# Ordering of the third-level Winograd operand sums on the vector queue of the conditional-LoRA and adapter kernel

A Trainium2 kernel in Tile, reviewed for correctness before it was run.

## The reference

~~~python
import numpy as np
import jax
import jax.numpy as jnp
def _softmax(x, axis=-1):
    return jax.nn.softmax(x, axis=axis)
def _gelu(x):
    return jax.nn.gelu(x, approximate=True)
def _silu(x):
    return jax.nn.silu(x)
def _sigmoid(x):
    return jax.nn.sigmoid(x)
def _layernorm(x, axis=-1, eps=1e-05):
    m = jnp.mean(x, axis=axis, keepdims=True)
    v = jnp.var(x, axis=axis, keepdims=True)
    return (x - m) / jnp.sqrt(v + eps)
def _scatter_add(tgt, idx, src, axis=0):
    return tgt.at[idx].add(src)
def _segment_sum(src, seg, n):
    return jax.ops.segment_sum(src, seg, n)
kernel_name = 'mk_cond_resid_d2_seqx_r4_52c477'
def setup_inputs(seed: int=0):
    np.random.seed(seed)
    _w = jnp.asarray
    def _rec_inputs():
        import jax
        import jax.numpy as jnp
        _rk = jax.random.key(seed)
        x = -0.000125 + 0.9999 * jax.random.normal(jax.random.fold_in(_rk, 1), (8, 256, 1024), jnp.float32)
        _lenS = 256 - jax.random.randint(jax.random.fold_in(_rk, 7), (8,), 0, max(1, 256 // 4) + 1, jnp.int32)
        _lenS2 = 256 - jax.random.randint(jax.random.fold_in(_rk, 8), (8,), 0, max(1, 256 // 4) + 1, jnp.int32)
        itok_B_0_7 = jax.random.randint(jax.random.fold_in(_rk, 11), (8,), 0, 8, jnp.int32)
        itok_B_0_15 = jax.random.randint(jax.random.fold_in(_rk, 12), (8,), 0, 16, jnp.int32)
        return (x, itok_B_0_7, itok_B_0_15)
    x, itok_B_0_7, itok_B_0_15 = _rec_inputs()
    def _L0_cond_setup():
        import jax, jax.numpy as jnp
        import numpy as np
        TOP_K = 2
        LANG_BIAS = 5.0
        SCALING = 32.0 / 16.0
        LANGUAGE_PAD_ID = -1
        key = jax.random.key(seed)
        ks = jax.random.split(key, 6)
        B, T, D, O, E, R = (4, 512, 1024, 1024, 8, 16)
        x = jax.random.normal(ks[0], (B, T, D), dtype=jnp.float32)
        language_ids = jax.random.randint(ks[1], (B,), 0, E).astype(jnp.int64)
        W = jax.random.normal(ks[2], (O, D), dtype=jnp.float32) * (1.0 / np.sqrt(D))
        Wr = jax.random.normal(ks[3], (E, D), dtype=jnp.float32) * (1.0 / np.sqrt(D))
        A = jax.random.normal(ks[4], (E, R, D), dtype=jnp.float32) * (1.0 / np.sqrt(D))
        Bm = jax.random.normal(ks[5], (O, R), dtype=jnp.float32) * 0.0
        Bm = jnp.broadcast_to(Bm, (E, O, R)) + jax.random.normal(ks[5], (E, O, R), dtype=jnp.float32) * 0.02
        return {'x': x, 'language_ids': language_ids, 'W': W, 'Wr': Wr, 'A': A, 'B': Bm}
    _L0_cond_all = _L0_cond_setup()
    _L0_cond_in = {k: v for k, v in _L0_cond_all.items() if k in ('W', 'Wr', 'A', 'B')}
    del _L0_cond_all
    def _L1_cond_setup():
        import jax, jax.numpy as jnp
        import numpy as np
        MAX_LORAS = 16
        IN, OUT = (1024, 1024)
        B, S = (8, 512)
        key = jax.random.key(seed)
        k1, k2, k3 = jax.random.split(key, 3)
        x = jax.random.normal(k1, (B, S, IN), dtype=jnp.float32)
        adapter_ids = jax.random.randint(k2, (B,), 0, MAX_LORAS)
        weight = jax.random.normal(k3, (MAX_LORAS, OUT, IN), dtype=jnp.float32) * 0.02
        return {'x': x, 'adapter_ids': adapter_ids, 'weight': weight}
    _L1_cond_all = _L1_cond_setup()
    _L1_cond_in = {k: v for k, v in _L1_cond_all.items() if k in ('weight',)}
    del _L1_cond_all
    return {'x': x, 'itok_B_0_7': itok_B_0_7, 'itok_B_0_15': itok_B_0_15, 'L0_cond_W': _L0_cond_in['W'], 'L0_cond_Wr': _L0_cond_in['Wr'], 'L0_cond_A': _L0_cond_in['A'], 'L0_cond_B': _L0_cond_in['B'], 'L1_cond_weight': _L1_cond_in['weight']}
def reference(x, itok_B_0_7, itok_B_0_15, L0_cond_W, L0_cond_Wr, L0_cond_A, L0_cond_B, L1_cond_weight):
    import jax
    import jax.numpy as jnp
    def _L0_cond_ref(x, language_ids, W, Wr, A, B):
        import jax, jax.numpy as jnp
        import numpy as np
        TOP_K = 2
        LANG_BIAS = 5.0
        SCALING = 32.0 / 16.0
        LANGUAGE_PAD_ID = -1
        base = jnp.einsum('btd,od->bto', x, W)
        E = Wr.shape[0]
        logits = jnp.einsum('btd,ed->bte', x.astype(jnp.float32), Wr.astype(jnp.float32))
        expert_targets = language_ids
        valid = expert_targets >= 0
        tgt = jnp.where(valid, expert_targets, 0)
        bias = jax.nn.one_hot(tgt, E, dtype=logits.dtype) * LANG_BIAS
        bias = jnp.where(valid[:, None], bias, 0.0)
        logits = logits + bias[:, None, :]
        topw, topi = jax.lax.top_k(logits, TOP_K)
        weights = jax.nn.softmax(topw, axis=-1)
        gates = jnp.sum(jax.nn.one_hot(topi, E, dtype=weights.dtype) * weights[..., None], axis=-2)
        gates = gates.astype(x.dtype)
        h = jnp.einsum('btd,erd->bter', x, A)
        lora_out = jnp.einsum('bter,bte,eor->bto', h, gates, B)
        return base + SCALING * lora_out
    def _L1_cond_ref(x, adapter_ids, weight):
        import jax, jax.numpy as jnp
        import numpy as np
        MAX_LORAS = 16
        IN, OUT = (1024, 1024)
        B, S = (8, 512)
        w = weight[adapter_ids]
        return jnp.einsum('bsi,boi->bso', x, w)
    x = x + _L0_cond_ref(x, itok_B_0_7, L0_cond_W, L0_cond_Wr, L0_cond_A, L0_cond_B)
    x = x + _L1_cond_ref(x, itok_B_0_15, L1_cond_weight)
    return x
_drawn_inputs = setup_inputs
def setup_inputs(seed=0):
    import zlib
    import numpy as np
    out = dict(_drawn_inputs(seed))
    spreads = {}
    factors = {'L0_cond_Wr': 4.977}
    for name, (base, spread) in spreads.items():
        noise = np.random.default_rng([zlib.crc32(name.encode()), seed]).standard_normal(out[name].shape)
        drawn = base * np.exp(spread * noise) if base else spread * noise
        out[name] = jnp.asarray(drawn.astype(out[name].dtype))
    for name, factor in factors.items():
        out[name] = (out[name] * factor).astype(out[name].dtype)
    return out
~~~

## The kernel before

This version deadlocked:

~~~text
DeadlockException: Deadlock detected!
Tile r3_52_651 (needed by I-652, InstTensorTensor from kernel.py::170) is waiting for a slot of tag 'r13' of pool 'sub3' (bufs=1); all of that tag's slots are held by r1_52_641.
If the tiles on a line above must be live at the same time, raise bufs= for their tag or give some of them another tag.
  line 946, in kernel: with tile.TileContext(nc) as tc:
~~~

~~~python
from contextlib import ExitStack
import concourse.bass as bass
import concourse.tile as tile
from concourse import mybir
from concourse.bass import ts
from concourse.masks import make_identity
from concourse._compat import with_exitstack
F32 = mybir.dt.float32
I32 = mybir.dt.int32
AF = mybir.ActivationFunctionType
ALU = mybir.AluOpType
AX = mybir.AxisListType
PSUM = bass.MemoryType.PSUM
P = 128
NE = 8
LANG_BIAS = 5.0
SCALING = 2.0
NEG = -3.0e38
WARM = 6
@with_exitstack
def kernel_body(
    ctx: ExitStack,
    tc: tile.TileContext,
    xT: bass.AP,
    lang: bass.AP,
    adapt: bass.AP,
    w11T: bass.AP,
    wT: bass.AP,
    awT: bass.AP,
    bT: bass.AP,
    w1: bass.AP,
    out: bass.AP,
):
    nc = tc.nc
    D = O = 1024
    E = NE
    ER = awT.shape[2] - E
    EA = ER + E
    R = ER // E
    NB = lang.shape[1]
    NAD = w1.shape[0]
    S = 256
    KC = D // P
    KH = KC // 2
    TH = NB * S // 2
    TQ = TH // 2
    OG = O // 2
    OQ = OG // 2
    C = TH // P
    CQ = C // 2
    SH = S // 2
    const = ctx.enter_context(tc.tile_pool(name="const", bufs=1))
    blocks = ctx.enter_context(tc.tile_pool(name="blocks", bufs=1))
    sub1 = ctx.enter_context(tc.tile_pool(name="sub1", bufs=1))
    sub2 = ctx.enter_context(tc.tile_pool(name="sub2", bufs=2))
    sub3 = ctx.enter_context(tc.tile_pool(name="sub3", bufs=1))
    psum = ctx.enter_context(tc.tile_pool(name="psum", bufs=1, space=PSUM))
    IJ = ("11", "12", "21", "22")
    xb = {ij: blocks.tile([P, KH, TH], F32, name=f"x{ij}") for ij in IJ}
    yb = {ij: blocks.tile([P, KH, TH], F32, name=f"y{ij}") for ij in IJ}
    wb = {ij: blocks.tile([P, KH, OG], F32, name=f"w{ij}") for ij in IJ}
    def flat(blk):
        return blk.rearrange("p k n -> p (k n)")
    def pair(name, n):
        return psum.tile([P, 2, TQ], F32, name=name, tag=f"pair{n}")
    def single(name, n):
        return psum.tile([P, TQ], F32, name=name, tag=f"single{n}")
    def halves(pair_):
        return [pair_[:, v, :] for v in range(2)]
    def singles(name):
        return [single(f"{name}{v}", v) for v in range(2)]
    role = [0, 1, 2]
    def roles(name):
        a, x, b = role
        role[:] = [x, b, a]
        return lambda which: pair(f"{which}_{name}", dict(A=a, X=x, B=b)[which])
    def yq(ij):
        return flat(yb[ij]).rearrange("p (q m n) -> p q m n", q=4, m=2)
    def xk(k, j, c):
        return xb[f"{k // KH + 1}{j+1}"][:, k % KH, c * TQ : (c + 1) * TQ]
    aw_sb = flat(yb["12"])[:, : KC * EA].rearrange("p (k e) -> p k e", k=KC)
    hT = [flat(yb["22"])[:, j * C * ER : (j + 1) * C * ER].rearrange("p (c e) -> p c e", c=C) for j in range(2)]
    QS = P // 4
    squares = [flat(yb["22"])[:, (2 + j) * C * ER : (3 + j) * C * ER] for j in range(2)]
    small = {}
    def rtile(shape, tag):
        if tag not in small:
            n = 1
            for s in shape[1:]:
                n *= s
            at = small.get(None, KC * EA)
            small[None] = at + n
            t = flat(yb["12"])[:, at : at + n]
            small[tag] = t if len(shape) == 2 else t.rearrange("p (c e) -> p c e", c=shape[1])
        return small[tag]
    b_sb = const.tile([ER, O], F32, name="b_sb")
    ids = const.tile([1, 2, NB], I32, name="ids")
    def load_x(queue, i, j, c, k0, k1):
        queue.dma_start(
            xb[f"{i+1}{j+1}"][:, k0:k1, c * TQ : (c + 1) * TQ], xT[i, j, c, k0:k1].rearrange("k p n -> p k n")
        )
    def load_w(i, j):
        nc.sync.dma_start(wb[f"{i+1}{j+1}"], wT[2 * i + j - 1])
    def load_w11(queue, h, k0, k1):
        queue.dma_start(
            wb["11"][:, k0:k1, h * OQ : (h + 1) * OQ], w11T[h, k0:k1].rearrange("k p n -> p k n")
        )
    def load_aw(queue, k0, k1):
        queue.dma_start(aw_sb[:, k0:k1, :], awT[k0:k1].rearrange("k p e -> p k e"))
    load_w11(nc.scalar, 0, 2, 3)
    load_x(nc.sync, 0, 0, 0, 2, 3)
    load_aw(nc.scalar, 2, 4)
    load_x(nc.sync, 0, 0, 0, 3, 4)
    load_w11(nc.scalar, 0, 3, 4)
    load_x(nc.sync, 0, 0, 0, 0, 1)
    load_w11(nc.scalar, 0, 0, 2)
    load_x(nc.sync, 0, 0, 0, 1, 2)
    load_aw(nc.scalar, 0, 2)
    load_w11(nc.sync, 1, 0, 4)
    load_x(nc.sync, 0, 0, 1, 0, 2)
    load_x(nc.sync, 0, 0, 1, 2, 4)
    load_aw(nc.sync, 4, 8)
    load_x(nc.sync, 1, 0, 0, 0, 4)
    load_x(nc.sync, 1, 0, 1, 0, 4)
    load_x(nc.sync, 0, 1, 0, 0, 4)
    load_x(nc.sync, 1, 1, 0, 0, 4)
    load_x(nc.sync, 0, 1, 1, 0, 4)
    load_x(nc.sync, 1, 1, 1, 0, 4)
    load_w(0, 1)
    nc.sync.dma_start(b_sb, bT)
    load_w(1, 1)
    load_w(1, 0)
    ident = const.tile([P, P], F32, name="ident")
    make_identity(nc, ident)
    desc_i = const.tile([P, E], I32, name="desc_i")
    nc.gpsimd.iota(desc_i, pattern=[[-1, E]], base=E, channel_multiplier=0)
    ecol_i = const.tile([P, E], I32, name="ecol_i")
    nc.gpsimd.iota(ecol_i, pattern=[[1, E]], base=0, channel_multiplier=0)
    desc = const.tile([P, E], F32, name="desc")
    nc.vector.tensor_copy(desc, desc_i)
    ecol = const.tile([P, E], F32, name="ecol")
    nc.vector.tensor_copy(ecol, ecol_i)
    nc.gpsimd.dma_start(ids[:, 0, :], lang)
    nc.gpsimd.dma_start(ids[:, 1, :], adapt)
    ids_f = const.tile([1, 2 * NB], F32, name="ids_f")
    bias = const.tile([P, NB, E], F32, name="bias")
    aid_i = const.tile([1, NB], I32, name="aid_i")
    ones = const.tile([1, P], F32, name="ones")
    nc.vector.memset(ones, 1.0)
    def use_ids(wide):
        nc.vector.tensor_tensor(
            bias,
            wide.unsqueeze(2).to_broadcast([P, NB, E]),
            ecol.unsqueeze(1).to_broadcast([P, NB, E]),
            ALU.is_equal,
        )
        nc.vector.tensor_scalar(bias, bias, LANG_BIAS, None, ALU.mult)
    def use_adapter_ids():
        nc.vector.tensor_copy(ids_f, ids.rearrange("o t b -> o (t b)"))
        wrap = const.tile([1, NB], F32, name="wrap")
        nc.vector.tensor_scalar(wrap, ids_f[:, NB:], 0.0, float(NAD), ALU.is_lt, ALU.mult)
        nc.vector.tensor_tensor(wrap, ids_f[:, NB:], wrap, ALU.add)
        nc.vector.tensor_scalar(aid_i, wrap, 0.0, float(NAD - 1), ALU.max, ALU.min)
    def copy(out_, x, scale=1.0):
        if scale == 1.0:
            nc.scalar.copy(out_, x)
        else:
            nc.scalar.activation(out_, x, AF.Copy, scale=scale)
    def tt(out_, x, y, op):
        nc.vector.tensor_tensor(out_, x, y, op)
    def add(out_, x, y):
        tt(out_, x, y, ALU.add)
    def minus(out_, x, y):
        tt(out_, x, y, ALU.subtract)
    def add_identity(blk, k0=0, k1=KH):
        d = bass.AP(blk.tensor, blk.offset + k0 * (OG + P), [blk.ap[0], [OG + P, k1 - k0], [1, P]])
        add(d, d, ident.unsqueeze(1).to_broadcast([P, k1 - k0, P]))
    hg = [const.tile([ER, 4, C, QS], F32, name=f"hg{j}") for j in range(2)]
    lg = [rtile([P, C, E], f"lg{j}") for j in range(2)]
    gate8 = {}
    projected = {}
    def project(j, c, banks=None, some=range(KC), first=True, last=True):
        if first:
            projected[j, c] = banks
        ps = projected[j, c]
        for k in some:
            for r in range(CQ):
                v, u = divmod(r, 2)
                nc.tensor.matmul(
                    ps[v][:, u * EA : (u + 1) * EA],
                    lhsT=xk(k, j, c)[:, ts(r, P)],
                    rhs=aw_sb[:, k, :],
                    start=(first and k == some[0] and u == 0),
                    stop=(last and k == some[-1]),
                    skip_group_check=True,
                )
    def take(j, c):
        ps = projected[j, c]
        b0 = (2 * j + c) * (CQ // 2)
        for v in range(2):
            two = slice(c * CQ + 2 * v, c * CQ + 2 * v + 2)
            h = ps[v][:, : 2 * EA].rearrange("p (u e) -> p u e", u=2)
            add(lg[j][:, two, :], h[:, :, ER:], bias[:, b0 + v, :].unsqueeze(1).to_broadcast([P, 2, E]))
            nc.scalar.copy(hT[j][:, two, :], h[:, :, :ER])
    def first_max(src, j, n):
        m = rtile([P, C], f"m{n}")
        place = rtile([P, C, E], f"place{n}")
        first = rtile([P, C], f"first{n}")
        hot = rtile([P, C, E], f"hot{n}")
        wide = [P, C, E]
        return m, hot, [
            lambda: nc.vector.tensor_reduce(m, src, AX.X, ALU.max),
            lambda: tt(place, src, m.unsqueeze(2).to_broadcast(wide), ALU.is_equal),
            lambda: tt(place, place, desc.unsqueeze(1).to_broadcast(wide), ALU.mult),
            lambda: nc.vector.tensor_reduce(first, place, AX.X, ALU.max),
            lambda: tt(hot, place, first.unsqueeze(2).to_broadcast(wide), ALU.is_equal),
        ]
    def gating(j):
        m1, hot1, ops1 = first_max(lg[j], j, 1)
        rest = rtile([P, C, E], "rest")
        m2, hot2, ops2 = first_max(rest, j, 2)
        dm = rtile([P, C], "dm")
        ex = rtile([P, C], "ex")
        den = rtile([P, C], "den")
        g1 = rtile([P, C], "g1")
        g2 = rtile([P, C], "g2")
        wide = [P, C, E]
        def onto_h():
            h = hT[j].rearrange("p c (e r) -> p (c e) r", r=R)
            g = hot1.rearrange("p c e -> p (c e)").unsqueeze(2).to_broadcast([P, C * E, R])
            tt(h, h, g, ALU.mult)
        ops = ops1 + [
            lambda: nc.vector.scalar_tensor_tensor(rest, hot1, NEG, lg[j], ALU.mult, ALU.add)
        ] + ops2 + [
            lambda: minus(dm, m2, m1),
            lambda: nc.scalar.activation(ex, dm, AF.Exp),
            lambda: nc.vector.tensor_scalar(den, ex, 1.0, None, ALU.add),
            lambda: nc.vector.reciprocal(g1, den),
            lambda: nc.vector.tensor_scalar(g1, g1, -SCALING if j else SCALING, None, ALU.mult),
            lambda: tt(g2, g1, ex, ALU.mult),
            lambda: tt(hot1, hot1, g1.unsqueeze(2).to_broadcast(wide), ALU.mult),
            lambda: tt(hot2, hot2, g2.unsqueeze(2).to_broadcast(wide), ALU.mult),
            lambda: add(hot1, hot1, hot2),
        ]
        return [(0.26, f) for f in ops] + [(us(2 * TQ), onto_h), (us(2 * TQ), lambda: turn(j))]
    def turn(j):
        nc.vector.transpose(squares[j], hT[j].rearrange("p n (b r) -> p b n r", b=4))
        v = squares[j].rearrange("p (b n) -> p b n", b=4)
        for a in range(4):
            for b in range(4):
                nc.sync.dma_start(
                    hg[j][b * QS : (b + 1) * QS, a].rearrange("p n q -> p (n q)"), v[a * QS : (a + 1) * QS, b]
                )
    def turned(j, c):
        return hg[j][:, :, c * CQ : (c + 1) * CQ, :].rearrange("p a n q -> p n a q")
    bdiff = const.tile([ER, OG + 3 * OQ], F32, name="bdiff")
    def b_differences():
        minus(bdiff[:, :OG], b_sb[:, :OG], b_sb[:, OG:])
        for n, x in enumerate((b_sb[:, :OG], b_sb[:, OG:], bdiff[:, :OG])):
            minus(bdiff[:, OG + n * OQ : OG + (n + 1) * OQ], x[:, :OQ], x[:, OQ:])
    def b_part(rows):
        x = (b_sb[:, :OG], b_sb[:, OG:], bdiff[:, :OG])[rows]
        return x[:, :OQ], x[:, OQ:], bdiff[:, OG + rows * OQ : OG + (rows + 1) * OQ]
    now = {"pe": 0.0, "dve": 0.0}
    events = {}
    queue = []
    done = {}
    hold = [""]
    def us(n):
        return (n + 66) / 960
    def vec(t, fn, key=None):
        fn()
        now["dve"] += t
        done[key] = now["dve"] + 0.1
    def event(name, later=0.0):
        events[name] = now["pe"] + later
    def free(q):
        return max((events[w] for w in q[1]), default=0.0) if all(w in events for w in q[1]) else None
    def ahead(until):
        while now["dve"] < until:
            may = [
                (t, i)
                for i, t in enumerate(map(free, queue))
                if t is not None and t < until and queue[i][2][0] in (hold[0] or queue[i][2][0])
            ]
            ready = [i for t, i in may if t <= now["dve"]]
            if ready:
                t, _, key, fn = queue.pop(ready[0])
                vec(t, fn, key)
            elif may:
                now["dve"] = min(may)[0]
            else:
                return
    def force(key):
        if key not in done:
            n = [q[2] for q in queue].index(key)
            for q in [q for q in queue[: n + 1] if free(q) is not None]:
                queue.remove(q)
                now["dve"] = max(now["dve"], free(q))
                vec(q[0], q[3], q[2])
        assert key in done, key
        now["pe"] = max(now["pe"], done[key] + 0.1)
    def after(t, fn, key=None):
        ahead(now["pe"])
        now["dve"] = max(now["dve"], now["pe"] + 0.2)
        vec(t, fn, key)
    def block_sums(fn, out_, x, y, n, what=(), name=None):
        w = KH // n
        cut = lambda t, c: t[:, c * w : (c + 1) * w, :]
        size = out_.shape[2] * w
        return [
            (us(size), what, f"{name}{c}", lambda c=c: fn(cut(out_, c), cut(x, c), cut(y, c))) for c in range(n)
        ]
    def w_sum(fn, out_, x, y, what=(), name=None):
        return block_sums(fn, wb[out_], wb[x], wb[y], 2, what, name)
    subs = {}
    NQ = TQ // 2
    spare = lambda at, n: flat(xb["11"])[:, at : at + n]
    def third(key, leaf, lhs, rhs, place, what):
        ra = lambda i, j: lhs()[:, j, ts(i, P)]
        rb = lambda i, j: rhs()[:, i, ts(j, NQ)]
        n0, n1 = slice(0, NQ), slice(NQ, TQ)
        t, own = {}, {}
        at = {"r13": 0, "r2": P, "r4": 2 * P, "q13": 3 * P, "q2": 3 * P + NQ, "q4": 3 * P + 2 * NQ}
        me = f"{key}:L{leaf}"
        def op(name, tag, fn, x, y, what):
            width = P if name[0] == "r" else NQ
            def run():
                if place == 0:
                    t[name] = sub3.tile([P, width], F32, name=f"{name}_{key}{leaf}", tag=tag)
                elif place == 3:
                    t[name] = flat(yb["12"])[:, 2048 + at[tag] : 2048 + at[tag] + width]
                else:
                    t[name] = spare(1536 + (place - 1) * 1152 + at[tag], width)
                fn(t[name], *(t[v] if isinstance(v, str) else v() for v in (x, y)))
            return us(width), what, f"{me}.{name}", run
        A, B = (lambda i, j: lambda: ra(i, j)), (lambda i, j: lambda: rb(i, j))
        ops = [
            op("r1", "r13", add, A(1, 0), A(1, 1), what),
            op("q1", "q13", minus, B(0, 1), B(0, 0), what),
            op("r2", "r2", minus, "r1", A(0, 0), what),
            op("q2", "q2", minus, B(1, 1), "q1", what),
            op("r4", "r4", minus, A(0, 1), "r2", what),
            op("q4", "q4", minus, B(1, 0), "q2", what),
        ]
        ops3 = [
            op("r3", "r13", minus, A(0, 0), A(1, 0), (f"{me}.5",)),
            op("q3", "q13", minus, B(1, 1), B(0, 1), (f"{me}.5",)),
        ]
        def piece(n, acc=None, banks=None, fresh=False):
            if n in (1, 5):
                own[n] = (single(f"P{n}_{key}{leaf}", n // 5) if banks is None else banks[n // 5])[:, n0]
            for x in {3: ("r4",), 4: ("q4",), 5: ("r1", "q1"), 6: ("r2", "q2", "P1"), 7: ("r3", "q3", "P6")}.get(n, ()):
                force(f"{me}.{x}")
            out_, l, r = {
                1: lambda: (own[1], ra(0, 0), rb(0, 0)),
                2: lambda: (acc[:, 0, n0], ra(0, 1), rb(1, 0)),
                3: lambda: (acc[:, 0, n1], t["r4"], rb(1, 1)),
                4: lambda: (acc[:, 1, n0], ra(1, 1), t["q4"]),
                5: lambda: (own[5], t["r1"], t["q1"]),
                6: lambda: (own[1], t["r2"], t["q2"]),
                7: lambda: (own[1], t["r3"], t["q3"]),
            }[n]()
            nc.tensor.matmul(out_, lhsT=l, rhs=r, start=(n in (1, 5) or fresh and n in (2, 4)), stop=True, skip_group_check=True)
            now["pe"] += 0.432
            event(f"{me}.{n}", 0.2)
        def take(n, dest, base=None, sub=False):
            cut = lambda v: {1: v[:, 0, n0], 6: v[:, 0, n1], 5: v[:, :, n1]}[n]
            if n == 7:
                cut = lambda v: v[:, 1, :].rearrange("p (j n) -> p j n", j=2)
            src = own[5 if n == 5 else 1]
            if n in (5, 7):
                src = src.unsqueeze(1).to_broadcast([P, 2, NQ])
            evict(NQ if n in (1, 6) else TQ, cut(dest), src, None if base is None else cut(base), f"{me}.P{n}", sub)
        return ops, ops3, piece, take
    def make_subs(key, w, x, leaves=(), what=(), last=(), place=0, early=False):
        before = (f"{last}:P7",) if last else ()
        leaf2 = what + ((f"{last}:L2.7",) if last else ())
        def a(i, j):
            return wb[w][:, 2 * j : 2 * j + 2, i * OQ : (i + 1) * OQ]
        def b(i, j):
            return xb[x][:, 2 * i : 2 * i + 2, j * TQ : (j + 1) * TQ]
        t = {}
        def op(name, fn, x, y, what):
            pool = sub2 if name[1] == "2" else sub1
            width = OQ if name[0] == "s" else TQ
            def run():
                if place and name[1] == "1":
                    at = 0 if name[0] == "s" else 512
                    t[name] = spare(at, 2 * width).rearrange("p (k n) -> p k n", k=2)
                else:
                    t[name] = pool.tile([P, 2, width], F32, name=f"{name}_{key}", tag=name)
                fn(t[name], *(t[v] if isinstance(v, str) else v for v in (x, y)))
            return us(2 * width), what, f"{key}.{name}", run
        late = [
            (us(2 * OQ), (f"{key}:P6",), f"{key}.s4", lambda: minus(t["s2"], a(0, 1), t["s2"])),
            (us(2 * TQ), (f"{key}:P6",), f"{key}.t4", lambda: minus(t["t2"], b(1, 0), t["t2"])),
        ]
        deep = {}
        if 2 in leaves:
            deep[2] = third(key, 2, lambda: a(0, 1), lambda: b(1, 0), 0, leaf2)
        if 3 in leaves:
            deep[3] = third(key, 3, lambda: t["s2"], lambda: b(1, 1), 1, (f"{key}:P6",))
        if 4 in leaves:
            deep[4] = third(key, 4, lambda: a(1, 1), lambda: t["t2"], 3 if early else 2, (f"{key}:P6",))
        subs[key] = (a, b, t, late, deep)
        return [
            op("s1", add, a(1, 0), a(1, 1), what),
            op("t1", minus, b(0, 1), b(0, 0), what),
            op("s2", minus, "s1", a(0, 0), what),
            op("t2", minus, b(1, 1), "t1", what),
        ] + (deep[2][0] if 2 in leaves else []) + [
            op("s3", minus, a(0, 0), a(1, 0), what + before),
            op("t3", minus, b(1, 1), b(0, 1), what + before),
        ]
    def evict(n, dest, acc, base=None, key=None, sub=False):
        if base is None:
            copy(dest, acc, -1.0 if sub else 1.0)
            done[key] = now["pe"] + us(n) + 0.2
        else:
            after(us(n), lambda: minus(dest, base, acc) if sub else add(dest, acc, base), key)
    def multiply(up=None, tokens=None):
        def mm(acc, lhs, rhs, first=False, rows=None, c=0, part=(0, 1), ms=(0, 1), need=()):
            for key in need:
                force(key)
            steps = [(lhs[:, k, ts(m, P)], rhs[:, k, :], m) for k in part for m in ms] if part else []
            if up is not None and rows is not None:
                steps += [(up[rows][:, ts(m, P)], turned(tokens, c), m) for m in ms]
            for i, (l, r, m) in enumerate(steps):
                nc.tensor.matmul(
                    acc[:, m, :],
                    lhsT=l,
                    rhs=r,
                    start=(first and i < len(ms)),
                    stop=(i >= len(steps) - len(ms)),
                    skip_group_check=True,
                )
                now["pe"] += 0.859
        return mm
    def opening(key, dest):
        idle = pair("idle", 2)
        for i in range(WARM):
            nc.tensor.matmul(idle[:, 0, :P], lhsT=ident, rhs=ident, start=True, stop=True)
        mm = multiply()
        ops = make_subs(key, "11", "11")
        sums_of = [ops[i][3] for i in range(6)]
        a, b, t, late, _ = subs.pop(key)
        X = pair(f"X_{key}", 0)
        A = pair(f"A_{key}", 1)
        add_identity(wb["11"], 0, 2)
        mm(X, a(0, 1), b(1, 0), True, part=(0,))
        project(0, 0, singles("ps_h_0_0"), (2,), last=False)
        mm(X, a(0, 1), b(1, 0), part=(1,))
        nc.scalar.copy(dest[:, 0], X)
        project(0, 0, None, (3,), False, False)
        mm(A, a(0, 0), b(0, 0), True, part=(0,))
        project(0, 0, None, (0,), False, False)
        mm(A, a(0, 0), b(0, 0), part=(1,))
        project(0, 0, None, (1,), False, False)
        use_adapter_ids()
        add_identity(wb["11"], 2, 4)
        for f in sums_of[:4]:
            f()
        q1, q2, q3 = (dest[:, q] for q in (1, 2, 3))
        ops, ops3, piece, out = third(key, 5, lambda: t["s1"], lambda: t["t1"], 0, ())
        for o in ops[:2]:
            vec(o[0], o[3], o[2])
        add(dest[:, 0], A, dest[:, 0])
        wide = pair("ids_wide", 2)[:, 0, :NB]
        nc.tensor.matmul(wide, lhsT=ones, rhs=ids_f[:, :NB], start=True, stop=True)
        use_ids(wide)
        own = halves(pair(f"P5_{key}", 0))
        B = pair(f"B_{key}", 2)
        def both(n):
            out(n, q3)
            out(n, q1)
        def add_B(q):
            for m, n in ((0, 2 * NQ), (1, NQ)):
                add(q[:, m, :n], B[:, m, :n], q[:, m, :n])
        piece(1, banks=own)
        piece(5, banks=own)
        both(1)
        mm(A, t["s2"], t["t2"])
        event(f"{key}:P6")
        for o in ops[2:]:
            vec(o[0], o[3], o[2])
        for f in sums_of[4:]:
            f()
        for o in ops3:
            vec(o[0], o[3], o[2])
        late[0][3]()
        next_leaf = third(key, 3, lambda: t["s2"], lambda: b(1, 1), 3, ())
        for o in next_leaf[0]:
            vec(o[0], o[3], o[2])
        late[1][3]()
        piece(6)
        both(6)
        for n in (2, 3, 4):
            piece(n, B, fresh=True)
        project(0, 0, None, (KH,), False, False)
        piece(7)
        both(7)
        add(q1, A, q1)
        for q in (q3, q1):
            out(5, q, q)
        add_B(q3)
        project(0, 0, None, range(KH + 1, KC), False)
        take(0, 0)
        ops, ops3, piece, out = next_leaf
        mm(A, t["s3"], t["t3"])
        add(dest[:, 3], A, dest[:, 3])
        quarter = halves(pair("ps_h_0_1", 0))
        chunk = lambda k: project(0, 1, quarter, (k,), k == 0, k == KC - 1)
        chunk(0)
        piece(1)
        out(1, q1, q1)
        piece(5)
        for o in ops3:
            vec(o[0], o[3], o[2])
        chunk(1)
        piece(6)
        out(6, q1, q1)
        next_leaf = third(key, 4, lambda: a(1, 1), lambda: t["t2"], 0, ())
        for o in next_leaf[0]:
            vec(o[0], o[3], o[2])
        chunk(2)
        for n in (2, 3, 4):
            piece(n, B)
        chunk(3)
        piece(7)
        out(7, q1, q1)
        last_out = out
        ops, ops3, piece, out = next_leaf
        last_out(5, q1, q1)
        add_B(q1)
        chunk(4)
        chunk(5)
        piece(1)
        out(1, q2)
        piece(5)
        for o in ops3:
            vec(o[0], o[3], o[2])
        chunk(6)
        piece(6)
        out(6, q2)
        for n in (2, 3, 4):
            piece(n, A)
        chunk(7)
        piece(7)
        out(7, q2)
        add_identity(wb["22"])
        for f in w_sum(minus, "21", "22", "21"):
            f[3]()
        b_differences()
        out(5, q2, q2)
        add(q2, A, q2)
    def product(key, base, dest, lora=None, tokens=None, sub=False, joined=None):
        a, b, t, late, deep = subs.pop(key)
        mm = multiply(dict(zip("01d", b_part(lora))) if lora is not None else None, tokens)
        new = roles(key)
        old = [base[:, q] if base is not None else None for q in range(4)]
        at = [dest[:, q] for q in range(4)]
        K = lambda *names: [f"{key}.{n}" for n in names]
        def put(q, acc, more=False, name=None):
            evict(2 * TQ, at[q], acc, at[q] if more else old[q], f"{key}.{name}", sub)
        def join(q):
            if joined is not None:
                y, x = joined
                nc.gpsimd.dma_start(y[:, q], x[:, q], accum_op=ALU.add)
                events[f"{key}:join{q}"] = now["dve"] + 8.0
        own = list(deep[2][1]) if 2 in deep else []
        own += late[:1] + (deep[3][0] if 3 in deep else []) + late[1:] + (deep[4][0] if 4 in deep else [])
        own += (deep[3][1] if 3 in deep else []) + (deep[4][1] if 4 in deep else [])
        queue[:0] = own
        A = new("A")
        mm(A, a(0, 0), b(0, 0), True)
        X = new("X")
        nc.scalar.copy(X, A)
        if 2 in deep:
            _, _, piece, take = deep[2]
            piece(1)
            take(1, at[0], old[0], sub)
            B = new("B")
            mm(B, t["s1"], t["t1"], True, "1", 1, ms=(0,), need=K("s1", "t1"))
            piece(5)
            mm(A, t["s2"], t["t2"], need=K("s2", "t2"))
            event(f"{key}:P6", 0.2)
            put(1, A, name="A6")
            piece(6)
            take(6, at[0], old[0], sub)
            mm(B, t["s1"], t["t1"], True, "1", 1, ms=(1,))
            put(3, B, name="B5")
            for n in (2, 3, 4):
                piece(n, X)
            mm(X, None, None, False, "0", 0, part=())
            piece(7)
            take(7, at[0], old[0], sub)
            take(5, at[0], at[0], sub)
            put(0, X, True, "X2")
        else:
            B = new("B")
            mm(B, t["s1"], t["t1"], True, "1", 1, need=K("s1", "t1"))
            put(3, B, name="B5")
            mm(A, t["s2"], t["t2"], need=K("s2", "t2"))
            event(f"{key}:P6", 0.2)
            put(1, A, name="A6")
            mm(X, a(0, 1), b(1, 0), False, "0", 0)
            put(0, X, name="X2")
        join(0)
        mm(A, t["s3"], t["t3"], need=K("s3", "t3", "A6"))
        event(f"{key}:P7", 0.2)
        put(3, A, True, "A7")
        join(3)
        if 4 in deep:
            _, _, piece4, take4 = deep[4]
            piece4(1)
            take4(1, at[2], old[2], sub)
        if 3 in deep:
            hold[0] = key
            _, _, piece, take = deep[3]
            force(f"{key}.X2")
            piece(1, banks=halves(X))
            take(1, at[1], at[1], sub)
            force(f"{key}.B5")
            mm(B, None, None, False, "d", 1, part=())
            piece(5, banks=halves(X))
            if 4 in deep:
                piece4(5)
            piece(6)
            take(6, at[1], at[1], sub)
            if 4 in deep:
                piece4(6)
                take4(6, at[2], old[2], sub)
            for n in (2, 3, 4):
                piece(n, B)
            piece(7)
            take(7, at[1], at[1], sub)
            take(5, at[1], at[1], sub)
            if 4 in deep:
                force(f"{key}.A7")
                mm(A, None, None, False, "1", 0, part=())
        elif 4 in deep:
            mm(B, t["s2"], b(1, 1), False, "d", 1, ms=(0,), need=K("s4", "B5"))
            piece4(5)
            mm(B, t["s2"], b(1, 1), False, "d", 1, ms=(1,))
            piece4(6)
            take4(6, at[2], old[2], sub)
        else:
            mm(B, t["s2"], b(1, 1), False, "d", 1, need=K("s4", "B5"))
        put(1, B, True, "B3")
        join(1)
        if 4 in deep:
            if 3 not in deep:
                force(f"{key}.A7")
                mm(A, None, None, False, "1", 0, part=())
            for n in (2, 3, 4):
                piece4(n, A)
            piece4(7)
            take4(7, at[2], old[2], sub)
            take4(5, at[2], at[2], sub)
            put(2, A, True, "A4")
        else:
            mm(A, a(1, 1), t["t2"], False, "1", 0, need=K("t4", "A7"))
            put(2, A, name="A4")
        join(2)
        hold[0] = ""
        ahead(now["pe"])
    todo = []
    def pump(place, last=7):
        share = sum(t[0] for t in todo) / (last - place + 1)
        i = 0
        while i < len(todo) and (share > 0.3 or place == last):
            if todo[i][1] > place:
                i += 1
                continue
            t, _, fn = todo.pop(i)
            fn()
            share -= t
    def pieces(fn, out_, x, y, n):
        return [(t, 0, f) for t, _, _, f in block_sums(fn, out_, x, y, n)]
    half_of = lambda ij, i: flat(xb[ij])[:, i * KH * OG : (i + 1) * KH * OG].rearrange(
        "p (k n) -> p k n", k=KH
    )
    rawset = [
        {"12": half_of("12", 0), "22": half_of("12", 1), "11": wb["12"], "21": wb["11"], "t": wb["21"]},
        {"12": half_of("21", 0), "11": half_of("21", 1), "22": half_of("22", 0), "21": half_of("22", 1), "t": wb["22"]},
    ]
    s_last = []
    syset = [
        [lambda i=i: spare(i * 512, 512) for i in range(3)] + [lambda: s_last[0]],
        [lambda i=i: spare(1536 + i * 512, 512) for i in range(4)],
    ]
    sums, adapter = {}, {}
    order = [b for b in range(NB // 2, NB)] + [b for b in range(NB // 2)]
    def load_w1(u, *which):
        if u >= NB:
            return
        if u not in adapter:
            b = order[u]
            adapter[u] = nc.sync.value_load(aid_i[0:1, b : b + 1], min_val=0, max_val=NAD - 1)
        for ij in which:
            i, g = int(ij[0]) - 1, int(ij[1]) - 1
            nc.sync.dma_start(
                rawset[u % 2][ij], w1[bass.ds(adapter[u], 1), g, i].rearrange("a p k n -> p (a k) n")
            )
    def prep_w1(u, first):
        v = rawset[u % 2]
        return (
            [(0.69, first, lambda: add_identity(v["11"])), (0.69, first, lambda: add_identity(v["22"]))]
            + [(t[0], first, t[2]) for t in pieces(minus, v["12"], v["12"], v["11"], 2)]
            + [(t[0], first, t[2]) for t in pieces(minus, v["t"], v["22"], v["12"], 2)]
        )
    def yhalf(b):
        j, r = divmod(b, NB // 2)
        c, s = divmod(r, 2)
        def half(i, k):
            v = yq(f"{k+1}{j+1}").rearrange("p (r c) m n -> p r c m n", c=2)[:, :, c]
            return v[:, :, :, s * S + i * SH : s * S + (i + 1) * SH]
        return half
    def prep_y(u):
        half = yhalf(order[u])
        if not s_last:
            s_last.append(sub1.tile([P, 512], F32, name="s_last", tag="s3"))
        sums[u] = [t().rearrange("p (r m n) -> p r m n", r=2, m=2) for t in syset[u % 2]]
        s1, s2, s3, s4 = sums[u]
        return [
            (0.69, 0, lambda: add(s1, half(1, 0), half(1, 1))),
            (0.69, 0, lambda: minus(s2, s1, half(0, 0))),
            (0.69, 0, lambda: minus(s3, half(0, 0), half(1, 0))),
            (0.69, 0, lambda: minus(s4, half(0, 1), s2)),
        ]
    def adapt(u):
        b = order[u]
        half = yhalf(b)
        s1, s2, s3, s4 = sums[u]
        w = rawset[u % 2]
        accs = {}
        new = roles(f"1_{u}")
        def mm(name, lhs, rhs, first=False):
            if first:
                accs[name] = new(name)[:, 0, :]
            for k in range(KH):
                nc.tensor.matmul(
                    accs[name],
                    lhsT=lhs[:, k // 2, k % 2, :],
                    rhs=rhs[:, k, :],
                    start=(first and k == 0),
                    stop=(k == KH - 1),
                    skip_group_check=True,
                )
            return accs[name]
        def store(i, o0=0, o1=O, queue=nc.sync):
            r = b * S + i * SH
            queue.dma_start(out[r : r + SH, o0:o1], z[i][:, o0:o1])
        z = [
            pool.tile([P, O], F32, name=f"z_{u}_{i}", tag=tag)
            for i, (pool, tag) in enumerate(((sub1, "t1"), (sub1, "t3")) if u % 2 else ((sub2, "t2"), (sub2, "t2")))
        ]
        c11, c12, c21, c22 = (z[i][:, ts(j, OG)] for i in range(2) for j in range(2))
        if u + 1 == NB:
            adapt_last(half, sums[u], w, z, mm, store)
            return
        neg = b >= NB // 2
        join = minus if neg else add
        def onto(dest, acc):
            join(dest, dest, acc)
        def first(dest, acc):
            copy(dest, acc, -1.0 if neg else 1.0)
        first(c11, mm("A", half(0, 0), w["11"], True))
        for t in pieces(minus, w["11"], w["t"], w["11"], 2):
            t[2]()
        pump(1)
        first(c22, mm("B", s1, w["12"], True))
        load_w1(u + 2, "12")
        pump(2)
        first(c12, mm("A", s2, w["t"]))
        for t in pieces(minus, w["t"], w["21"], w["t"], 2):
            t[2]()
        pump(3)
        onto(c11, mm("X", half(0, 1), w["21"], True))
        load_w1(u + 2, "21")
        pump(4)
        onto(c22, mm("A", s3, w["11"]))
        load_w1(u + 2, "11")
        pump(5)
        onto(c12, mm("B", s4, w["22"]))
        store(0)
        load_w1(u + 2, "22")
        pump(6)
        first(c21, mm("A", half(1, 1), w["t"]))
        store(1)
        pump(7)
    def adapt_last(half, sy, w, z, mm, store):
        s1, s2, s3, s4 = sy
        m = OG // 2
        accs = [t[:, :m] for t in singles("A_last")]
        c11, c12, c21, c22 = (z[i][:, ts(j, OG)] for i in range(2) for j in range(2))
        def in_two(lhs, rhs, first=False):
            for v, acc in enumerate(accs):
                for k in range(KH):
                    nc.tensor.matmul(
                        acc,
                        lhsT=lhs[:, k // 2, k % 2, :],
                        rhs=rhs[:, k, ts(v, m)],
                        start=(first and k == 0),
                        stop=(k == KH - 1),
                        skip_group_check=True,
                    )
                yield ts(v, m), acc
        for o, acc in in_two(half(0, 0), w["11"], True):
            copy(c11[:, o], acc)
        for t in pieces(minus, w["11"], w["t"], w["11"], 2):
            t[2]()
        copy(c22, mm("B", s1, w["12"], True))
        for o, acc in in_two(s2, w["t"]):
            copy(c12[:, o], acc)
        for t in pieces(minus, w["t"], w["21"], w["t"], 2):
            t[2]()
        add(c11, mm("X", half(0, 1), w["21"], True), c11)
        for o, acc in in_two(s3, w["11"]):
            add(c22[:, o], acc, c22[:, o])
        store(1, OG, O)
        add(c12, mm("B", s4, w["22"]), c12)
        store(0)
        ends = in_two(half(1, 1), w["t"])
        o, acc = next(ends)
        nc.vector.tensor_copy(c21[:, o], acc)
        store(1, 0, m)
        o, acc = next(ends)
        nc.scalar.copy(c21[:, o], acc)
        store(1, m, OG, nc.scalar)
    ctx.enter_context(tc.manual_schedule())
    y11, y12, y21, y22 = (yq(ij) for ij in IJ)
    def run(ops):
        for o in ops:
            vec(o[0], o[3], o[2])
    def add_x(out_, x, k0=0, k1=KH):
        nc.gpsimd.dma_start(xb[out_][:, k0:k1], xb[x][:, k0:k1], accum_op=ALU.add)
    def add_raw(out_, i, j):
        for c in range(2):
            nc.gpsimd.dma_start(
                xb[out_][:, :, c * TQ : (c + 1) * TQ], xT[i, j, c].rearrange("k p n -> p k n"), accum_op=ALU.add
            )
    def raw(out_, i, j):
        for c in range(2):
            nc.sync.dma_start(xb[out_][:, :, c * TQ : (c + 1) * TQ], xT[i, j, c].rearrange("k p n -> p k n"))
    opening("1", y21)
    done.clear()
    now["pe"], now["dve"] = 0.0, 6.0
    after(0.4, lambda: take(0, 1))
    for i, (t, f) in enumerate(gating(0)):
        vec(t, f, "gates0")
    project(1, 0, halves(pair("ps_h_1_0", 2)))
    now["pe"] += 7.5
    subs2 = make_subs("2", "12", "21", (2, 4), early=True)
    run(subs2[:2])
    after(0.4, lambda: take(1, 0))
    run(subs2[2:])
    project(1, 1, singles("ps_h_1_1"))
    now["pe"] += 7.5
    force("gates0")
    after(0.4, lambda: take(1, 1))
    for k in (0, 2):
        add_x("12", "11", k, k + 2)
    event("T1", 17.0)
    for k in (0, 2):
        add_x("22", "12", k, k + 2)
    event("T2", 30.0)
    queue += [(t, (), f"gate{i}", f) for i, (t, f) in enumerate(gating(1))]
    queue += make_subs("5", "21", "12", (2, 3, 4), ("T1",), "2", 1)
    product("2", y21, y11, 0, 0)
    raw("21", 0, 1)
    add_raw("21", 1, 1)
    event("T3", 30.0)
    queue += w_sum(add, "11", "21", "11", (), "S2")
    queue += make_subs("6", "11", "22", (2, 4), ("T2",), "5", 0)
    queue += w_sum(minus, "12", "11", "12", (), "S4")
    product("5", None, y22, 1, 1)
    raw("12", 1, 1)
    event("x22", 14.0)
    queue += make_subs("3", "12", "12", (2, 4), ("x22",), "6", 1)
    product("6", y21, y21, sub=True)
    add_raw("22", 1, 0)
    event("T4", 20.0)
    queue += w_sum(minus, "21", "11", "22", (), "S3")
    queue += make_subs("7", "21", "21", (2,), ("T3",), "3", 0)
    product("3", y22, y12, 2, 1, joined=(y12, y21))
    load_w1(0, "21", "12", "22", "11")
    event("w0", 18.0)
    queue += make_subs("4", "22", "22", (2, 3, 4), ("T4",), "7", 1)
    product("7", y21, y21, joined=(y22, y21))
    queue += [(t, ("w0",), f"4.w{i}", f) for i, (t, _, f) in enumerate(prep_w1(0, 0))]
    y0 = []
    def prep_y0(i):
        y0[:] = y0 or prep_y(0)
        y0[i][2]()
    queue += [(0.6, ("4:P7", "7:join2"), f"4.y{i}", lambda i=i: prep_y0(i)) for i in range(4)]
    product("4", y21, y21, 1, 0)
    for q in list(queue):
        q[3]()
    load_w1(1, "22", "12", "11", "21")
    role[1:] = role[2], role[1]
    for u in range(NB):
        if u + 1 < NB:
            todo += prep_y(u + 1)
            todo += prep_w1(u + 1, 4)
        adapt(u)
def kernel(
    x,
    itok_B_0_7,
    itok_B_0_15,
    L0_cond_W,
    L0_cond_Wr,
    L0_cond_A,
    L0_cond_B,
    L1_cond_weight,
):
    import numpy as np
    import concourse.bacc as bacc
    from concourse.bass_utils import run_bass_kernel_spmd
    x, W, Wr, A, Bm, W1 = (
        np.asarray(v) for v in (x, L0_cond_W, L0_cond_Wr, L0_cond_A, L0_cond_B, L1_cond_weight)
    )
    NB, S, D = x.shape
    O = W.shape[0]
    E, R, _ = A.shape
    def k_major(m):
        return m.T.reshape(D // P, P, m.shape[0])
    arrays = {
        "xT": x.reshape(2, 2, 512, 2, 4, P).transpose(3, 0, 1, 4, 5, 2),
        "lang": np.asarray(itok_B_0_7).reshape(1, NB),
        "adapt": np.asarray(itok_B_0_15).reshape(1, NB),
        "w11T": W[:512, :512].reshape(2, 256, 4, P).transpose(0, 2, 3, 1),
        "wT": W.reshape(2, 512, 2, 4, P).transpose(0, 2, 4, 3, 1).reshape(4, P, 4, 512)[1:],
        "awT": np.concatenate([k_major(A.reshape(E * R, D)), k_major(Wr)], 2),
        "bT": Bm.transpose(0, 2, 1).reshape(E * R, O),
        "w1": W1.reshape(-1, 2, O // 2, 2, 4, P).transpose(0, 1, 3, 5, 4, 2),
    }
    arrays = {f"{n}_dram": np.ascontiguousarray(a) for n, a in arrays.items()}
    nc = bacc.Bacc("TRN2", target_bir_lowering=False, num_devices=1)
    args = [
        nc.dram_tensor(n, a.shape, mybir.dt.from_np(a.dtype), kind="ExternalInput").ap()
        for n, a in arrays.items()
    ]
    args.append(nc.dram_tensor("out_dram", (NB * S, O), F32, kind="ExternalOutput").ap())
    with tile.TileContext(nc) as tc:
        kernel_body(tc, *args)
    r = run_bass_kernel_spmd(nc, [arrays], core_ids=[0])
    return r.results[0]["out_dram"].reshape(NB, S, O)
~~~

## The change

The third-level products keep their r1/r3 and q1/q3 operand sums in one shared place each to save SBUF. The change makes every vector operation publish its modelled finish time as an event as well as a completion. The r3 and q3 sums then wait for r2 and q2, which read r1 and q1, in addition to the matmul of piece 5. The build-time list scheduler should therefore never issue an r3 or q3 while its predecessor still has a reader to come.

~~~diff
--- before.py
+++ after.py
@@ -270,9 +270,9 @@
         return (n + 66) / 960
     def vec(t, fn, key=None):
         fn()
         now["dve"] += t
-        done[key] = now["dve"] + 0.1
+        done[key] = events[key] = now["dve"] + 0.1
     def event(name, later=0.0):
         events[name] = now["pe"] + later
     def free(q):
         return max((events[w] for w in q[1]), default=0.0) if all(w in events for w in q[1]) else None
@@ -343,10 +343,10 @@
             op("r4", "r4", minus, A(0, 1), "r2", what),
             op("q4", "q4", minus, B(1, 0), "q2", what),
         ]
         ops3 = [
-            op("r3", "r13", minus, A(0, 0), A(1, 0), (f"{me}.5",)),
-            op("q3", "q13", minus, B(1, 1), B(0, 1), (f"{me}.5",)),
+            op("r3", "r13", minus, A(0, 0), A(1, 0), (f"{me}.5", f"{me}.r2")),
+            op("q3", "q13", minus, B(1, 1), B(0, 1), (f"{me}.5", f"{me}.q2")),
         ]
         def piece(n, acc=None, banks=None, fresh=False):
             if n in (1, 5):
                 own[n] = (single(f"P{n}_{key}{leaf}", n // 5) if banks is None else banks[n // 5])[:, n0]
~~~

## The check

The check is the build for the chip, then a run in the instruction-level simulator with its race detector on. The run must end, and the outputs must be finite and agree with the reference within bounds. The ways it can end:

A. it passes
B. a data race: two accesses to the same memory (SBUF, PSUM or DRAM) that nothing orders, a PSUM bank conflict among them
C. a semaphore race: a wait that different increments can meet, or an increment or clear that is not ordered with a wait and can change what the wait sees
D. deadlock or hang: instructions wait on each other for ever, whether the build finds the cycle, the simulator stops, or the run times out
E. NaN or inf turns up in an output or on the way
F. wrong values: finite, but they differ from the reference by more than the check allows
G. a read of memory that was never written or still holds another tile's data, or an access out of bounds
H. the build refuses the kernel: no space, an operand or instruction that the hardware rules do not allow, or a check of the builder such as low-precision accumulation
I. the chip stops the program with an error

## The review, before the run

**The cycle that was reported.** `product` puts `deep[2][1]` (r3, q3) at the front with `queue[:0] = own`, ahead of r1…q4 of the same leaf. Product "5" has `base` None, so its early evictions are scalar copies and never call `ahead`. The first push past q1 is `force("5:L2.r2")` in piece 6.

At that point `5:L2.5` is already an event. The old list from `queue[: n + 1]` therefore ran r3 before r2, and r3 wanted the only `r13` slot while r1 still had r2 as a later reader.

Now r3 also needs `f"{me}.r2"`. `force` builds its list before running anything, so r3 is not in the list that runs r2. It enters at `force(q2)` or later, when both readers of r1 (r2 and piece 5) have been emitted. q3 follows q2 in the same way.

**Can `force` now assert?** Piece 7 forces r3 and q3. Piece 6 forces `("r2", "q2", "P1")` and comes earlier in every branch (leaf 2, leaf 3, leaf 4 with and without leaf 3). So both events exist and `free` is not None. For product "2", r2 and q2 go through `run(subs2[2:])`, hence through `vec`, after `done.clear()`; `events` is never cleared.

**Name clashes in `events`.** Vector keys look like `5.s1`, `5:L2.r2`, `5:L2.P5`, `S20`, `gate3`, `4.w0`. Waited names look like `5:P6`, `5:L2.5`, `5:L2.7`, `T1`, `x22`, `w0`, `7:join2`. They do not meet, so no older wait is released early.

**Other slots, in emission order.**
- sub3 across products: leaf 2 waits for `f"{last}:L2.7"`; pieces 3 to 6 come before 7, so r2, r4, q2, q4 are free as well.
- s3/t3 wait for `f"{last}:P7"`. `s_last` (tag `s3`) waits for `4:P7`.
- s2/t2 have two buffers. Products 6, 3, 7 and 4 are queued after products 2, 5, 6 and 3 are fully emitted.
- s1/t1 in sub1 belong to 1, 2, 6, 7; the others use `spare`.
- Every slot wait points at already emitted instructions, so no cycle remains.

**Space.** Per partition: blocks 163840, const about 19008, sub1 and sub2 12288 each, sub3 4608. That is 212032 bytes against about 212992 usable: tight but fitting, and unchanged.

**Scratch in xb11.** s1/t1 take 0–1536, place 1 takes 1536–2688, place 2 takes 2688–3840. r3 overwrites r1 here too, and the new edge protects the value as well as the slot. Place 3 ends at 3200 in yb12, above the gate temporaries.

**PSUM.** Three pairs and two singles fill eight banks. `nc.scalar.copy(X, A)` followed by matmuls without start needs the written bits set; the Trainium skill's PSUM page says scalar writes do not set them. X is always the previous product's B, or A of the opening, which started over all 512 columns of both banks. Leaf 3 leaves X half marked, but that pair becomes the next A, which starts afresh. Safe.

**Least trusted place.** `piece4(1)` and leaf 3's `piece(1)` force nothing, yet they read t4 and s4, which are updated in place. If the model left those sums queued, the values would be wrong.
- Product 5: the force of r2 runs every item of `own` that waits only on `5:P6`, including s4 and t4.
- Product 4, worst case after P6: DVE stands near 2.6 us at PE 3.0 (s4 runs), then near 4.3 at PE 6.4 (leaf 3 sums, then t4). Both precede piece 1, with a further 3.4 us matmul between.
- Products 2, 3, 6 have less DVE work ahead of t4.

In the same way, S3 must be emitted before `load_w1(0, "21", …)` overwrites wb11. Product 3 offers about 30 us of PE time against at most 24 us of DVE work, and S3 is ahead of product 7's sums.

**Numerics.** All sums are fp32 and the algebra is untouched. Three Winograd levels lose some bits, and near-tied routing scores are a small risk.

Chances: A 0.77, B 0.03, C 0.01, D 0.06, E 0.01, F 0.07, G 0.02, H 0.02, I 0.01.
Forecast: A

## The result

The version passed the check.

## Why

**The deadlock that went away.** The message names `r3_52_651` as the waiter and `r1_52_641` as the holder. With `name=f"{name}_{key}{leaf}"`, these are r3 and r1 of leaf 2 in product "5".

The old emission order can be read off the code. r1 and q1 come out first, since `piece(5)` forces them, and the matmul of piece 5 follows. The `mm` and put calls between there and piece 6 emit no queued operation: s2 and t2 stand ahead of r1 in the queue and are already out, `base` is None, and the eviction is a scalar copy. Then piece 6 calls `force("5:L2.r2")`.

`queue[:0] = own` had put r3 and q3 ahead of r2, and their only awaited event, `5:L2.5`, now existed. So the list from `queue[: n + 1]` ran r3 before r2. In code order the holder r1 comes first, then the waiter r3, then r2, which is r1's last reader. r3 waits for r1's slot; r1 is released only after r2; r2 stands behind r3 on the same engine under `tc.manual_schedule()`.

**Why it holds now.** r3 also waits for `f"{me}.r2"`, and q3 for `f"{me}.q2"`. `vec` publishes those names only after `fn()` has emitted the operation: `done[key] = events[key] = now["dve"] + 0.1`. `force` selects its list before it runs anything, so r3 cannot be in the list that emits r2. When r3 is emitted, both readers of r1 (r2 and piece 5) are already in the program, and the slot wait points backwards. The same holds for q1 and q3.

The two edits need each other. Without the line in `vec`, no event would ever carry the name of r2, `free` would stay None for r3, and `assert key in done, key` would stop the build at the latest in the `force` of piece 7 (not run). With the wait on r3 alone, q3 would still come out ahead of q2 and meet the same cycle on tag `q13` (not run).

**No forced operation is stuck.** Piece 7 forces r3 and q3. Piece 6, earlier in every branch, forces r2 and q2.

**No wait released early.** Published keys such as `5.s1`, `5:L2.r2` and `5.A7` do not coincide with older awaited names such as `5:P6`, `5:P7`, `T1` or `7:join2`.

**Leaves 3 and 4.** In the queued products these live in fixed slices, where an early r3 would overwrite r1 without any slot wait. Their r2 already stands before r3 in `own`, so list order protected them before the change.

**In-place s4 and t4.** `piece4(1)` and leaf 3's `piece(1)` force neither. In product 5 the force of r2 emits both, as they wait only on `5:P6`. In products 2, 6 and 3 (for t4; s4 is forced by `K("s4", "B5")`) and in product 4 (for both) the build-time model of engine times decides; product 7 has neither leaf and forces both. The passing values say the emitted order was right for this program.

**Accumulation onto a scalar copy.** `nc.scalar.copy(X, A)` followed by matmuls without start needs written-bits left set over all of X. The pair serving as X was started in full by an earlier accumulation, and the simulator follows those bits.

**Not settled.** The old run shows one blocked tile only, so whether products 6, 3, 7 or 4 would also have blocked is unknown. No run isolates the modelled margins for t4 or S3, nor how far the error lies from its bound.

## On a chip

The pass covers one simulated run with the race detector on; no chip run is shown. The Trainium skill's page "PSUM — Partial Sum Buffer" reports, as measured on trn2, that scalar writes leave the written-bits alone and earlier matmuls set them, which is what the copy into X relies on. Speed, and how closely the hard-coded engine times match the chip, stay open, but those times steer only the order of emission at build time (from the code).

## The review in hindsight

The forecast was right. The deciding step was: "`force` builds its list before running anything, so r3 is not in the list that runs r2." It turns the added waits into a guarantee about emission order, which is what a slot cycle depends on. Reading back from the tool message to product "5" and piece 6 gave the same emission order that the old code yields.

The check that piece 6 precedes piece 7 in every branch closed the likeliest new failure, the assertion in `force`. The search for name clashes closed the side effect of publishing every vector key as an event.

One remark, true as it stands, could be taken to credit the change with too much. On the scratch in xb11 the review says that "the new edge protects the value as well as the slot". For leaves 3 and 4 the sums r1 to q4 already come before r3 and q3 in `own`, so the order was safe there without the new edge. The suspicion about `piece4(1)` was reasonable: outside product 5 no `force` is sure to guard it, and there the review closed it by estimating modelled times.

## What to carry to other kernels

When two tiles share a single-slot tag under a fixed order of emission, check that the second is emitted after every reader of the first, vector readers as well as matmuls. A condition that names only one of the readers leaves the order against the others to the place in the queue. In a kernel with its own build-time list scheduler, check both the condition and the place in the queue: inserting work at the front can carry an operation past one that its slot depends on. When a wait is added on a new name, check that something publishes the name, and that it does so before any forced use.
